# A change to a kernel

A Trainium2 kernel in raw Bass. Each change is traced through the code before it is run; then its result is given, and at the end why.

## The inputs

From the reference program:

~~~python
kernel_name = 'mk_gnn_resnorm_d2_gnn_r16_c739b2'
~~~

The reference program's inputs, by name, type and shape:

~~~text
x: float32 [6250, 256]
src: int32 [100000]
dst: int32 [100000]
edge_attr_64: float32 [100000, 64]
L0_gnn_W1: float32 [320, 256]
L0_gnn_b1: float32 [256]
L0_gnn_W2: float32 [256, 256]
L0_gnn_b2: float32 [256]
L0_gnn_Wg: float32 [320, 256]
L0_gnn_bg: float32 [256]
L0_gnn_gamma: float32 [256]
L0_gnn_beta: float32 [256]
L1_gnn_W: float32 [256, 256]
L1_gnn_b: float32 [256]
~~~

## The kernel

This version passes the check below. Parts that the changes do not touch are left out, as marked.

~~~python
import math
from contextlib import ExitStack
import numpy as np
import concourse.bass as bass
import concourse.mybir as mybir
P = 128
GROUP = 512
TILES = 4
STEP = 2 * TILES
HOP_SLOTS = 4
HOT_TURNS = 4
HOP_STEP = HOP_SLOTS * TILES
CHUNK = 7
P_SLOTS = 4
EPS = 1e-5
DENSE = 124
# ... lines 17 to 22 left out
CODES = 5
PAIRED = 83
# ... lines 25 to 31 stand in the diff
MARGIN = 2
F32 = mybir.dt.float32
# ... lines 34 to 44 left out
class Dense:
    def __init__(self, nodes, edges, blocks):
        self.tiles = DENSE * TILES
        self.scale = nodes * (P / edges) ** 2
        self.lower = [math.floor(self.scale * max(n - SLACK, 0) ** 2) - 1 for n in range(self.tiles + 1)]
        self.upper = [math.ceil(self.scale * (n + SLACK) ** 2) + 1 for n in range(self.tiles + 1)]
# ... lines 51 to 55 left out
        for k in range(SEGMENTS):
            self.first.append(0 if k == 0 else min(u for u, (n, many, _) in enumerate(self.units)
                                                   if self.upper[n + many] >= self.span * k))
# ... lines 59 to 91 left out
    def complete(self, m):
# ... lines 93 to 110 left out
    def turns(self, groups):
        entry, step = self.shared, 0
        entry_ends, step_ends = [entry], [step]
        complete = [self.complete(m) for m in range(self.blocks - 2)]
        for _ in range(groups):
            can = sum(self.per_block for last in complete if last < entry) - step
            on_tensor, on_scalar = SCATTER_COST, 0
            while entry < self.entries and self.free_after(entry) * self.per_block <= step:
                on_tensor += self.tensor_cost(entry)
                on_scalar += self.scalar_cost(entry)
                if max(on_tensor - TENSOR_TURN, on_scalar - SCALAR_TURN) > 0:
                    on_tensor -= self.tensor_cost(entry)
                    break
                entry += 1
            step += min((TENSOR_TURN - int(on_tensor)) // STEP_COST, can)
            entry_ends.append(entry)
            step_ends.append(step)
        assert entry == self.entries and step == self.steps - 2 * self.per_block
        return entry_ends, step_ends
def share(first, last, part, parts):
    return range(first + (last - first) * part // parts, first + (last - first) * (part + 1) // parts)
def gnn_kernel(nc, x, src, dst, edge_attr, W1, b1, W2, b2, Wg, bg, gamma, beta, Wl, bl, out):
    N, H = x.shape
    E, DE = edge_attr.shape
    KC = H // P
    H2 = 2 * H
    NG = -(-E // GROUP)
    R = NG // 2
    HR = NG // HOP_SLOTS
    NT = NG * TILES
    OVERLAP = NG * GROUP - E
    NB = -(-N // P)
    NC = NB // CHUNK
    TAIL = N - (NB - 1) * P
    HD = H + 1
    HP = H + 2
    assert KC * P == H and 2 * DE == P and NG % HOP_SLOTS == 0 and R <= P and OVERLAP < GROUP
    assert H2 == 512 and HR > 2 and NC * CHUNK == NB and NB <= P and TAIL % 2 == 0
    EDGE_ROWS = 96
    assert EDGE_ROWS < R - 1
    plan = Dense(N, E, NB)
    ND, NE, NA, NM = plan.tiles, plan.entries, plan.tile_entries, plan.blocks
    SHARED = plan.shared
    tile_entries = [plan.tile_entries_of(e) for e in range(NE)]
    entry_of = [e for e in range(NE) for _ in tile_entries[e]]
    DR = DENSE // 2
    SPARSE = NG - DENSE
    WIDEST = max(width for _, _, width in RUNS)
    PITCH = plan.span + WIDEST
# ... lines 160 to 166 stand in the diff
    w_l_saved = nc.dram_tensor("w_l_saved", (P, KC * H), F32, kind="Internal").ap()
    counts_saved = nc.dram_tensor("counts_saved", (NM - BLOCKS, P, NB, P), F16, kind="Internal").ap()
    with ExitStack() as ctx:
        def sb(name, shape, dt=F32):
            return ctx.enter_context(nc.sbuf_tensor(name, shape, dt))
        def sem(name):
            return ctx.enter_context(nc.semaphore(name))
        banks = ctx.enter_context(nc.psum_tensor("banks", [P, 8, 512], F32))
        ARENA = 127296
        arena_at = (nc.sbuf_base + 31) // 32 * 32
        sb("arena", [P, (arena_at - nc.sbuf_base + ARENA) // 4 + 1])
# ... lines 178 to 236 left out
        hot_half = at("hot_half", 120064, [P, HOT_TURNS * TILES, P], F16)
# ... lines 238 to 250 left out
        place_f = sb("place_f", [P, 1])
        block_starts = sb("block_starts", [P, NB])
        pair = 2 * GROUP
        x3 = x3_room.rearrange("p (t n) -> p t n", n=H)
        assert 9 * pair <= (NB - 1) * H
# ... lines 256 to 269 left out
        base_rows, base_lo = (setup_room[:, 1536 + 2 * R * k:1536 + 2 * R * (k + 1)].rearrange(
            "p (s r) -> p s r", s=2) for k in range(2))
        base_i, base_lo_i = (setup_room[:, 2048 + 256 * k:2048 + 256 * k + 2 * R].bitcast(I32).rearrange(
            "p (s r) -> p s r", s=2) for k in range(2))
        covered = sb("covered", [P, 2])
        base_row = sb("base_row", [1, 2, R], I32)
        fits = sb("fits", [1, 1], I32)
        src_t = sb("src_t", [P, NT], I32)
        lo_t = sb("lo_t", [P, NT], BF16)
        low_c = sb("low_c", [P, ND])
# ... lines 280 to 287 stand in the diff
        eps = sb("eps", [P, 1])
        gathered = sb("gathered", [P, 2, TILES, H2])
# ... lines 290 to 294 left out
        hop_rows = start_room.bitcast(F16).rearrange("p (s j n) -> p s j n", s=HOP_SLOTS, j=TILES)
# ... lines 296 to 315 left out
        codes_ready column_cleared built strip_ready evac_done column_added
# ... lines 317 to 319 left out
        S = {n: sem(n) for n in names}
# ... lines 321 to 375 left out
        complete = [2 * math.ceil((math.ceil(E * math.sqrt(P * CHUNK * (c + 1) / N) / GROUP) + MARGIN) / 2)
                    for c in range(NC - 1)] + [NG]
        assert all(complete[c] < complete[c + 1] for c in range(NC - 1))
        EARLY = NC - 3
        begins = [g + 2 for g in complete]
# ... lines 381 to 391 left out
        assert all(g % 2 == 0 for g in upper_at) and stored_at[-1] <= NG - 4 and begins[NC - 2] + CHUNK < NG
# ... lines 393 to 400 stand in the diff
        late_blocks = list(range(KEPT_BLOCKS, NM)) + list(range(CHUNK * MIXED, KEPT_BLOCKS)) + list(range(CHUNK * MIXED))
        late_rows = [CHUNK * c + t for c in in_turn for t in range(CHUNK)]
        assert sorted(late_blocks) == list(range(NM)) and sorted(late_rows) == list(range(NB))
# ... lines 404 to 413 left out
        def plan_last():
            ends, halves = [STEPS_AHEAD], []
            for turn in range(SPARSE):
                tiles = 0
                while tiles < 2 and len(halves) < CHUNK * (NC - 1):
                    c = LAST[len(halves) // CHUNK]
                    if turn <= complete[c] - DENSE or dense_until(c) and (turn < 1 or late_done(ends[-2]) < dense_until(c)):
                        break
                    if tiles and ends[-1] < plan.steps:
# ... lines 423 to 425 left out
                ends.append(min(plan.steps, ends[-1] + (LAST_TURN - SCATTER_COST - LAST_COST * tiles) // STEP_COST))
            assert ends[SPARSE - 2] == plan.steps
            assert len(halves) == CHUNK * (NC - 1)
            return ends, halves + list(range(2 * SPARSE, 2 * SPARSE + NB - len(halves)))
# ... lines 430 to 474 left out
        def _(sp):
            def load_rows(to, of):
                sp.dma_start(to, of).then_inc(S["rows_loaded"], 16)
            def load_x(c):
                for rows, parts_of, tiles in chunk_pieces(c):
                    sp.dma_start(agg[parts_of, tiles, 0:H], by_block(x, rows)).then_inc(S[f"x_loaded{c}"], 16)
# ... lines 481 to 489 left out
            sp.wait_ge(S["agg_cleared"], 1)
            load_x(NC - 1)
            sp.wait_ge(S["w_copied"], 1)
            sp.dma_start(w_l_saved, w_l_store).then_inc(S["w_l_stored"], 16)
            sp.wait_ge(S["fits_known"], 1)
            sp.wait_ge(S["agg_cleared"], 2)
            for c in range(NC):
                for rows, parts_of, tiles in chunk_pieces(c):
                    sp.dma_start(x3[parts_of, tiles, :], by_block(x, rows)).then_inc(S[f"x3_moved{c}"], 16)
            def load_ea(i, s):
                g = 2 * i + s
                wait_count(sp, S["ea_split"], g - 1)
# ... lines 502 to 506 left out
                sp.dma_start(ea[:, s, :, :], rows.rearrange("(p j) d -> p j d", j=TILES)).then_inc(
                    S[f"ea_loaded{s}"], 16)
            def store_parts(k, c):
                sp.wait_ge(S[f"h{k}_part_ready"], parts_until(k, c))
                for rows, parts_of, tiles in chunk_pieces(c):
                    sp.dma_start(by_block(hop_table[k], rows), parts[parts_of, tiles, :]).then_inc(S[f"hop_stored{k}"], 16)
            def keep_x3(c):
                sp.wait_ge(S["node_rows"], rows_until(c))
                if c == NC - 1:
                    sp.wait_ge(S["node_work"], NODE_END - OWN_ROWS)
                sp.dma_start(by_block(x3_saved, whole_rows(c)), x3[:, CHUNK * c:CHUNK * (c + 1), :]).then_inc(
# ... lines 518 to 523 left out
            with sp.If(in_order):
# ... lines 525 to 537 left out
                for s in range(2):
                    load_ea(R - 1, s)
# ... lines 540 to 543 left out
            with sp.Else():
                for s in range(2):
                    load_ea(0, s)
                load_edges(1, R - 1)
                for s in range(2):
                    load_ea(R - 1, s)
# ... lines 550 to 553 left out
            for m in range(KEPT_BLOCKS):
                j = m % BLOCKS
                sp.wait_ge(S["evac_done"], plan.complete(m) + 1)
                sp.wait_ge(S["column_added"], added(plan.complete(m) + 1))
                sp.dma_start(counts_saved[m], counts[:, 0:NB, P * j:P * (j + 1)]).then_inc(S[f"counts_kept{j}"], 16)
            for c in in_turn:
                store_parts(1, c)
            def load_x3(q):
                c = LAST[q]
                sp.wait_ge(S[f"x3_moved{c}"], 16 * (chunk_copies(c) + KEPT))
                if q < NC - 1:
                    wait_count(sp, S[f"y_stored{q % 2}"], 16 * (q // 2))
# ... lines 566 to 572 stand in the diff
            for kept in range(BLOCKS):
                sp.wait_ge(S[f"counts_kept{kept}"], 16 * (KEPT_BLOCKS // BLOCKS))
            loaded = 0
            for i in range(KEPT_BLOCKS):
                if i == 0:
                    sp.wait_ge(S["part_free"], NC)
                elif i < RING:
                    sp.wait_ge(S["h1_multiplied"], BLOCKS)
                else:
# ... lines 582 to 584 left out
                    sp.wait_ge(S["h1_multiplied"], BLOCKS + i - RING + 1)
                wait_count(sp, S[f"counts_back{i % RING}"], 16 * (i // RING))
                sp.dma_start(ring[:, i % RING, :, :], counts_saved[late_blocks[BLOCKS + i]]).then_inc(
# ... lines 588 to 592 left out
            for j in range(RING):
                sp.wait_ge(S[f"counts_back{j}"], 16 * len(range(j, KEPT_BLOCKS, RING)))
            for q in range(loaded, NC):
                load_x3(q)
            for s in range(2):
                sp.wait_ge(S[f"y_stored{s}"], 16 * sum(chunk_copies(LAST[q]) for q in range(s, NC, 2)))
        @block.gpsimd
        def _(pool):
# ... lines 601 to 622 left out
            def gather(table, rows, slots, first, done, free, each, g):
                n = g - first
                wait_count(pool, S[free], each * (n - slots + 1))
                for j in range(TILES):
                    c = TILES * g + j
                    pool.indirect_dma_start(
                        out=rows[:, n % slots, j, :], out_offset=None, in_=table[:, :],
                        in_offset=bass.IndirectOffsetOnAxis(ap=src_t[:, c:c + 1], axis=0),
                    ).then_inc(S[f"{done}{n % slots}"], 16)
# ... lines 632 to 647 left out
            for g in range(NG):
                if g >= 3:
                    lower_msg(g - 3)
                gather(p_table, gathered, 2, 0, "p_gathered", "gate_added", 2, g)
# ... lines 652 to 659 stand in the diff
        @block.tensor
        def _(pe):
# ... lines 662 to 698 left out
            def spread_bases():
# ... lines 700 to 702 left out
                nc.tensor.transpose(banks[0:1, 4, 2 * P:2 * P + R], span_max[0:R, :], ident[0:R, 0:R]).then_inc(
# ... lines 704 to 818 left out
            def build(e):
                of = plan.banks_of(e)
                wait_count(pe, S["evac_done"], plan.last_in_banks(e) + 1)
# ... lines 822 to 835 left out
            with pe.If(in_order):
                edge_steps(scatter, False)
                pe.wait_ge(S["hidden_ready"], KC * NG)
                pe.wait_ge(S["gate_added"], 2 * NG)
# ... lines 840 to 843 left out
            def multiply(m, b):
                if b == 0:
                    pe.wait_ge(S["evac_done"], plan.complete(m) + 1)
                    pe.wait_ge(S["column_added"], added(plan.complete(m) + 1))
                    wait_count(pe, S["h0_dense_added"], m - 1)
                if m == 0 and b % CHUNK == 0:
                    pe.wait_ge(S["h0_part_ready"], parts_until(0, b // CHUNK))
                last = nc.tensor.matmul(banks[:, 4 + m % 2, 0:H2], counts[:, b, P * (m % BLOCKS):P * (m % BLOCKS + 1)],
# ... lines 852 to 858 stand in the diff
                m, b = late_blocks[i], late_rows[place_in] if i < BLOCKS else place_in
                if i < BLOCKS:
                    if step == 0:
                        pe.wait_ge(S["evac_done"], NE)
# ... lines 863 to 865 left out
                else:
                    slot, loads = (i - BLOCKS) % RING, (i - BLOCKS) // RING + 1
# ... lines 868 to 874 stand in the diff
                last = nc.tensor.matmul(banks[:, late_bank(i), 0:H2], pairs_of, parts[:, b, :], start=place_in == 0,
# ... lines 876 to 878 left out
                elif i == BLOCKS - 1 and place_in == 2 * CHUNK - 1:
                    last.then_inc(S["part_free"], 1)
            def scatter_hop(k, turn, j):
                if j == 0:
                    pe.wait_ge(S[f"h{k}_gathered{turn % HOP_SLOTS}"], 16 * TILES * (turn // HOP_SLOTS + 1))
# ... lines 884 to 887 left out
                for half in range(2):
                    last = nc.tensor.matmul(banks[:, bank_of_turn(k, turn), 0:H], hot_half[:, turn % HOT_TURNS * TILES + j, :],
                                            hop_rows[:, turn % HOP_SLOTS, j, H * half:H * (half + 1)],
# ... lines 891 to 893 left out
            def turn_h(n):
                c = LAST[n // CHUNK]
                if n % CHUNK == 0:
                    wait_count(pe, S["h1_agg_added"], complete[c] - DENSE)
# ... lines 898 to 915 left out
            def hop(k):
                ends = late_ends if k else step_ends
                if k == 0:
                    for e in range(SHARED):
                        build(e)
# ... lines 921 to 927 stand in the diff
                                build(e)
                        if k == 1 and place_in % 4 == 0:
                            last_stage(2 * turn + place_in // 4)
                        for step in share(ends[turn], ends[turn + 1], place_in, PLACES):
                            if k == 0:
                                multiply(step // NB, step % NB)
                            else:
# ... lines 935 to 947 stand in the diff
                    def add_block(b, first, final):
# ... lines 949 to 954 left out
                    add_block(0, True, False)
# ... lines 956 to 962 stand in the diff
                    pe.wait_ge(S[f"h{k}_slow_hot"], g * NB + w + 1)
                    for j in range(TILES):
                        of = rows_of(j)
                        for n, rows in enumerate(of):
                            last = nc.tensor.matmul(banks[:, 6, 0:H], spread_by[:, j, :], rows, start=j == 0 and n == 0,
                                                    stop=j == TILES - 1 and n == len(of) - 1)
                    last.then_inc(S[f"h{k}_slow_scattered"], 1)
                pe.wait_ge(S[f"h{k}_slow_added"], (g + 1) * NB + 1)
            def hop_anywhere(k):
                if k == 0:
# ... lines 973 to 979 stand in the diff
                    pe.sem_inc(S["h1_multiplied"], NM)
# ... lines 981 to 994 stand in the diff
                    for half in range(2 * SPARSE):
# ... lines 996 to 1001 left out
            for half in range(2 * SPARSE, last_half):
                last_stage(half)
        @block.scalar
        def _(act):
# ... lines 1006 to 1101 left out
            def upper_rows(c):
# ... lines 1103 to 1107 left out
                nc.scalar.activation(parts[:, tiles, 0:H], agg[:, tiles, 0:H], ACT.Copy, scale=UPPER).then_inc(
# ... lines 1109 to 1113 left out
            with act.If(in_order):
                for g in range(-4, 2):
                    step(g // 2, g % 2)
                with act.Fori(1, begins[1] // 2) as i:
                    for s in range(2):
                        step(i, s)
                for g in range(begins[1], NG):
                    if g in upper_at:
                        upper_rows(upper_at.index(g))
# ... lines 1123 to 1127 left out
            with act.Else():
                over_groups(act, lambda i, s: step(i, s, False), -4, NG)
                act.wait_ge(S["agg_added"], NG)
# ... lines 1131 to 1134 left out
            def upper_hop_rows(c):
                tiles = slice(CHUNK * c, CHUNK * (c + 1))
                act.wait_ge(S[f"scaled{c}"], CHUNK)
# ... lines 1138 to 1144 stand in the diff
            def load_base(e):
                coming.append(act.value_load(code_base_i[0:1, e:e + 1], min_val=0, max_val=plan.span))
            def evacuate(e):
                if e + 1 < NE:
# ... lines 1149 to 1156 left out
                wait_count(act, S["evac_done"], e)
                if e == SHARED:
                    act.wait_ge(S["column_added"], SHARED)
                if k:
                    act.wait_ge(S["h0_multiplied"], BLOCKS * (k - 1) + plan.touches(e) + 1)
                    for j in range(plan.touches(e) + 1):
                        act.wait_ge(S[f"counts_kept{j}"], 16 * k)
                nc.scalar.copy(in_blocks_of(e, coming.pop(0) + shared, width - shared), product_of(e, int(shared))).then_inc(
                    S["evac_done"], 1)
            load_base(0)
            for e in range(NE):
                evacuate(e)
            for c in in_turn:
# ... lines 1170 to 1208 left out
        def _(dve):
            done = [0]
            def then(instruction):
                done[0] += 1
                instruction.then_inc(S["self_dve"], 1)
                dve.wait_ge(S["self_dve"], done[0])
# ... lines 1215 to 1235 left out
            nc.vector.tensor_reduce(span_max[0:R, :], span_f[0:R, :], AX.X, ALU.max).then_inc(S["rows_made"], 1)
# ... lines 1237 to 1351 left out
            def decide():
# ... lines 1353 to 1356 left out
                nc.vector.scalar_tensor_tensor(out=fits[:, :], in0=widest, scalar=float(P), in1=agrees, op0=ALU.is_lt,
                                               op1=ALU.mult)
                for k in range(SEGMENTS):
                    for e, end, firsts in plan.pieces(k):
                        nc.vector.tensor_scalar(some[:, e:end], expected[:, firsts], plan.span * float(k), 0.0, ALU.subtract,
                                                ALU.max)
                then(nc.vector.tensor_scalar(outside, agrees, -1.0, 1.0, ALU.mult, ALU.add))
                then(nc.vector.tensor_scalar(some[:, 0:NE], some[:, 0:NE], float(plan.span), outside, ALU.min, ALU.mult))
                then(nc.vector.scalar_tensor_tensor(out=code_base[0:1, :], in0=code_base[0:1, :], scalar=agrees,
                                                    in1=some[:, 0:NE], op0=ALU.mult, op1=ALU.add))
                nc.vector.tensor_copy(code_base_i, code_base[:, :]).then_inc(S["fits_known"], 1)
            def split_rows():
                dve.wait_ge(S["base_turned"], 1)
                nc.vector.tensor_copy(base_i, banks[:, 4, 0:2 * R].rearrange("p (s r) -> p s r", s=2))
                then(nc.vector.tensor_reduce(widest, banks[0:1, 4, 2 * P:2 * P + R], AX.X, ALU.max))
                for c in range(NC - 1):
                    later = banks[0:1, 4, 0:2 * R].rearrange("p (s r) -> p s r", s=2)[:, :, complete[c] // 2:R]
                    then(nc.vector.tensor_reduce(least_base, later, AX.X, ALU.min))
                    then(nc.vector.tensor_single_scalar(too_low[:, 2 * c:2 * c + 2], least_base,
                                                        float(P * CHUNK * (c + 1)), ALU.is_lt))
# ... lines 1377 to 1381 left out
                nc.vector.tensor_single_scalar(first_row[:, :].rearrange("p (r s) -> p r s", s=2), by_pair, place[:, 0:1],
# ... lines 1383 to 1390 stand in the diff
                nc.vector.tensor_tensor(w_e_lo[:, :], w_e[:, :], w_e_hi[:, :].bitcast(F32), ALU.subtract).then_inc(
# ... lines 1392 to 1452 left out
            def message(turn, s, g):
                wait_count(dve, S["scattered"], g - 1)
                for half in range(2):
                    dve.wait_ge(S["core_done"], 2 * g + half + 1)
                    dve.wait_ge(S["gate_ready"], 2 * g + half + 1)
                    nc.vector.tensor_tensor(msg_of(msg, s, half), banks[:, 4 + half, :].rearrange("p (j n) -> p j n", j=2),
                                            gate[:, 2 * half:2 * half + 2, :], ALU.mult).then_inc(S["msg_ready"], 1)
# ... lines 1460 to 1470 left out
            def add_window(turn, s, g):
# ... lines 1472 to 1478 left out
                row = dve.value_load(at, min_val=0, max_val=NB - 1)
                dve.wait_ge(S["scattered"], end)
                wait_count(dve, S["agg_added"], adds_until(g))
                for later, takes in ((0, first_row), (1, next_row)):
                    where = block_of(agg, row + later, HD)
# ... lines 1484 to 1486 left out
            def add_anywhere(turn, s, g):
                with dve.Fori(0, NB) as w:
# ... lines 1489 to 1494 left out
                    where = block_of(agg, w, HD)
                    nc.vector.tensor_tensor(where, where, banks[:, 6, 0:HD], ALU.add).then_inc(S["slow_added"], 1)
# ... lines 1497 to 1588 left out
            def lower_rows(k, c, tiles):
                dve.wait_ge(S[f"h{k}_part_upper"], parts_until(k, c))
                nc.vector.scalar_tensor_tensor(out=parts[:, tiles, H:H2], in0=agg[:, tiles, 0:H], scalar=UPPER,
                                               in1=parts[:, tiles, 0:H], op0=ALU.mult, op1=ALU.subtract).then_inc(
                    S[f"h{k}_part_ready"], tiles.stop - tiles.start)
            def lower_chunk(k, c):
                lower_rows(k, c, slice(CHUNK * c, CHUNK * (c + 1)))
            def node_in_edges(g, place_in):
                for c in range(NC - 1):
                    if begins[c] <= g < begins[c + 1]:
                        if g == begins[c] and place_in == 0:
                            dve.wait_ge(S["agg_added"], adds_until(complete[c]))
# ... lines 1601 to 1642 left out
            def add_column(e):
# ... lines 1644 to 1649 left out
                wait_count(dve, S["evac_done"], e)
                wait_count(dve, S["column_added"], e)
                where = counts[:, :, ds(first_of.pop(e), 1)].rearrange("p b c -> p (b c)")
                nc.vector.tensor_tensor(where, where, strips[:, e % STRIPS, :], ALU.add).then_inc(S["column_added"], 1)
            in_order = dve.value_load(fits[0:1, 0:1], min_val=0, max_val=1)
            with dve.If(in_order):
                for g in range(-4, 2):
                    step_in_order(g // 2, g % 2)
                with dve.Fori(1, begins[0] // 2) as i:
                    for odd in range(2):
                        step_in_order(i, odd)
                for g in range(begins[0], NG + 2):
                    step_in_order(g // 2, g % 2)
                dve.wait_ge(S["agg_added"], adds_until(NG))
                lower_chunk(0, EARLY)
                node_stage(NC - 1, 0, NODE_PIECES + 2 * OWN_ROWS)
                dve.wait_ge(S["node_work"], NODE_END)
                for c in range(EARLY + 1, NC):
                    lower_chunk(0, c)
            with dve.Else():
                dve.sem_inc(S["slow_added"], 1)
                over_groups(dve, step_anywhere, -4, NG + 2)
                dve.wait_ge(S["agg_added"], NG)
# ... lines 1673 to 1676 left out
                for c in range(NC):
                    lower_chunk(0, c)
                dve.sem_inc(S["column_added"], SHARED)
            dve.wait_ge(S["node_work"], NODE_END)
            nc.vector.tensor_tensor(dinv_square[:, :], dinv[:, :], dinv[:, :], ALU.mult).then_inc(S["dinv_squared"], 1)
            def scale_row(t):
# ... lines 1683 to 1691 stand in the diff
                                        wide[:, 0:P].unsqueeze(1).to_broadcast([P, TILES, P]),
                                        lo_t[:, t:t + TILES].unsqueeze(2).to_broadcast([P, TILES, P]),
                                        ALU.is_equal).then_inc(S[f"h{k}_hot_ready"], 1)
# ... lines 1695 to 1708 stand in the diff
                m, bank = (late_blocks[i], late_bank(i)) if k else (i, 4 + i % 2)
                dve.wait_ge(S[f"h{k}_multiplied"], i + 1)
                dve.wait_ge(S[f"h{k}_agg_added"], max(1, agg_seen[0]))
                for half, done in ((0, "dense_half"), (1, "dense_added")):
                    rows, product = agg[:, m, 0:H], banks[:, bank, H * half:H * (half + 1)]
                    if half:
                        dve.wait_ge(S[f"h{k}_dense_half"], i + 1)
                    scale = 1.0 / UPPER if m < NM - 2 else covered[:, m - NM + 2:m - NM + 3]
                    last = nc.vector.scalar_tensor_tensor(out=rows, in0=product, scalar=scale, in1=rows, op0=ALU.mult,
                                                          op1=ALU.add)
                    last.then_inc(S[f"h{k}_{done}"], 1)
            def logit_rows(n):
# ... lines 1721 to 1725 left out
                nc.vector.scalar_tensor_tensor(out=logit_rows_t[:, n % 4, :], in0=banks[:, logit_bank(n), 0:H],
                                               scalar=dinv[:, t:t + 1], in1=bias_l, op0=ALU.mult,
# ... lines 1728 to 1745 left out
            def finish(q):
# ... lines 1747 to 1753 left out
                nc.vector.tensor_tensor(last_shift[:, of], last_less[:, of], last_scale[:, of], ALU.mult).then_inc(
                    S["y_shift"], 1)
                dve.wait_ge(S["y_shift"], q + 1)
                for j in range(1, CHUNK, 2):
                    n = CHUNK * q + j
                    nc.vector.tensor_scalar(rows[:, j, :], rows[:, j, :], last_scale[:, n:n + 1], last_shift[:, n:n + 1],
                                            ALU.mult, ALU.add).then_inc(S["y_ready_dve"], 1)
            def last_stage(half):
# ... lines 1762 to 1766 left out
                at_chunk(finish, half, 4, 2 * SPARSE)
            def hop(k):
                ends = late_ends if k else step_ends
                if k == 0:
# ... lines 1771 to 1775 left out
                        if e:
                            add_column(e - 1)
# ... lines 1778 to 1784 stand in the diff
                                for a in tile_entries[e]:
                                    make_codes(a + CODES_AHEAD)
                        if place_in == 1:
                            hot_hop(k, turn + HOT_TURNS - 1)
                        if place_in == PLACES // 2:
                            add_hop(k, turn - 1)
                            agg_seen[0] = turn
                        if k == 1 and place_in % 4 == 2:
                            last_stage(2 * turn + place_in // 4)
                    if turn and k == 0:
                        for m in range(ends[turn - 1] // NB, ends[turn] // NB):
                            add_dense(0, m)
                            dve.wait_ge(S["h0_dense_added"], m + 1)
                            scale_row(m)
                    if turn and k == 1:
# ... lines 1800 to 1837 stand in the diff
                    dve.wait_ge(S["far_signed"], 3 * n + 1)
                    nc.vector.tensor_copy(place_f[:, :], column(src_t, TILES * g + j)).then_inc(S["far_signed"], 1)
                    dve.wait_ge(S["far_signed"], 3 * n + 2)
                    nc.vector.tensor_scalar(far, far, place_f[:, 0:1], None, ALU.mult).then_inc(S["far_ready"], 1)
# ... lines 1842 to 1844 left out
                    with dve.Fori(0, NB) as b:
                        dve.wait_ge(S["far_free"], NB * n + b + 1)
                        nc.vector.tensor_scalar(low_hot[0][:, :], banks[:, 5, 0:P], place[:, 0:1], column(block_starts, b),
                                                ALU.add, ALU.is_equal).then_inc(S["far_hot"], 1)
# ... lines 1849 to 1855 stand in the diff
                with dve.Fori(0, NB) as w:
                    dve.wait_ge(S[hop_of + "slow_added"], g * NB + w + 1)
# ... lines 1858 to 1862 left out
                    where = block_of(agg, w, H)
                    nc.vector.scalar_tensor_tensor(out=where, in0=banks[:, 6, 0:H], scalar=scale, in1=where, op0=ALU.mult,
                                                   op1=ALU.add).then_inc(S[hop_of + "slow_added"], 1)
                dve.wait_ge(S[hop_of + "slow_added"], (g + 1) * NB + 1)
            def hop_anywhere(k):
# ... lines 1868 to 1877 stand in the diff
                if k == 0:
                    for t in range(NB):
                        scale_row(t)
                    for c in in_turn:
                        lower_chunk(1, c)
                else:
                    for half in range(2 * SPARSE):
# ... lines 1885 to 1895 left out
            for half in range(2 * SPARSE, last_half):
# ... lines 1897 to 1912 left out
~~~

## The check

Each version is built for the chip and then run in the instruction-level simulator with its race detector on. The run must end, and the outputs must be finite and agree with the reference within bounds. A version can fail by a data race, a semaphore race, a deadlock, NaN or inf, wrong values, a read of memory that it has not written, or a refusal by the build. The simulator fills memory that was never written with NaN and refuses most reads of bytes that still belong to an earlier tile. The race detector takes semaphore waits and drains, with what follows from them, as order. Queue order serves between TensorE's matmuls and transposes, except in the row-tile case below; on another engine it does not order a compute instruction's write after an earlier compute instruction's read, whatever the distance. It also counts as data races, when nothing orders them, two engines on one PSUM bank and 32-partition quadrant, reads included; two matmuls from different row tiles of one tiling mode into one bank and quadrant; and two Pool instructions in which different Q7 cores both read or both write the same 16 partitions, the cores being counted from each operand's start partition. A wait on an engine's compute instruction covers its earlier compute instructions. Most reads of SBUF or PSUM bytes last written under another tensor's name are refused, padding included.

## Change 1, to the kernel above

~~~diff
--- before.py
+++ after.py
@@ -25,7 +25,7 @@
 CODES_AHEAD = CODES - 2
 STRIPS = 6
 PLACES = 8
-STEP_COST, SCATTER_COST, TENSOR_TURN, SCALAR_TURN = 21, 100, 650, 650
+STEP_COST, SCATTER_COST, TENSOR_TURN, SCALAR_TURN = 21, 100, 575, 600
 LAST_COST, LAST_TURN, STEPS_AHEAD, SPREAD_FROM = 130, 500, 110, 14
 RING = 3
 UPPER = 2048.0
@@ -160,7 +160,11 @@
     assert DENSE % 2 == 0 and (RUN + 1) * P < 2048 and plan.first[0] == 0 and SHARED < plan.first[1]
     assert all((end - first) % many == 0 for first, end, many, _ in plan.runs)
     assert all(w * NB <= 512 or w % 2 == 0 and w * NB <= 1024 for _, _, w in RUNS)
-    entry_ends, step_ends = plan.turns(SPARSE)
+    NF = NM - 2
+    FIRST = [min(g for g in range(0, DENSE, 2) if plan.upper[TILES * (g + 2)] >= P * NF), DENSE]
+    TURNS = [NG - FIRST[0], SPARSE]
+    EXTRA = FIRST[1] - FIRST[0]
+    entry_ends, step_ends = plan.turns(TURNS[0])
     p_table = nc.dram_tensor("p_table", (N, H2), F32, kind="Internal").ap()
     hop_table = [nc.dram_tensor(f"hop_table{k}", (N, H2), F16, kind="Internal").ap() for k in range(2)]
     x3_saved = nc.dram_tensor("x3_saved", (NB * P, H), F32, kind="Internal").ap()
@@ -280,8 +284,8 @@
         code_c = sb("code_c", [P, NA])
         first_row = sb("first_row", [P, NG])
         next_row = sb("next_row", [P, NG])
-        first_of_hop = sb("first_of_hop", [P, SPARSE])
-        next_of_hop = sb("next_of_hop", [P, SPARSE])
+        first_of_hop = sb("first_of_hop", [P, TURNS[0]])
+        next_of_hop = sb("next_of_hop", [P, TURNS[0]])
         agg = sb("agg", [P, NB + 1, HP])
         dinv = sb("dinv", [P, NB])
         dinv_square = sb("dinv_square", [P, NB])
@@ -393,8 +397,12 @@
         def rows_until(c):
             return CHUNK * (c + 1) - (c == NC - 1) * OWN_ROWS
         MIXED = (NM - 1) // CHUNK
-        in_turn = [c for c in range(NC) if c != MIXED] + [MIXED]
-        assert MIXED * CHUNK <= NM - 2 and complete[MIXED] > DENSE >= complete[MIXED - 1]
+        in_turn = [c for c in range(NC - 1) if c != MIXED] + [MIXED, NC - 1]
+        assert MIXED * CHUNK <= NF < MIXED * CHUNK + CHUNK and complete[MIXED] > DENSE and complete[MIXED - 1] <= FIRST[0]
+        def lowered_at(c):
+            passed = min(t for t in range(TURNS[0]) if step_ends[t + 1] >= (NF - 1) * NB + CHUNK * (c + 1))
+            built_by = min(t for t in range(TURNS[0]) if entry_ends[t + 1] == NE)
+            return max(passed, built_by) + 2
         LAST = [2, 3, 0, 4, 1, 5, NC - 1]
         assert sorted(LAST) == list(range(NC)) and LAST[-1] == NC - 1
         KEPT_BLOCKS = NM - BLOCKS
@@ -566,7 +574,7 @@
                 else:
                     sp.wait_ge(S["h1_multiplied"], NM)
                 sp.dma_start(last_rows(q), by_block(x3_saved, whole_rows(c))).then_inc(S[f"x3_moved{c}"], 16)
-            sp.wait_ge(S["h0_multiplied"], NM)
+            sp.wait_ge(S["evac_done"], NE)
             sp.wait_ge(S["w_l_stored"], 16)
             sp.dma_start(w_l_turned.rearrange("p k n -> p (k n)"), w_l_saved).then_inc(S["final_loaded"], 16)
             sp.dma_start(bias_l, bl.partition_broadcast(P)).then_inc(S["final_loaded"], 16)
@@ -652,8 +660,8 @@
             for g in range(NG - 3, NG):
                 lower_msg(g)
             pool.wait_ge(S["hop_stored0"], 16 * all_copies)
-            for g in range(DENSE, NG):
-                gather(hop_table[0], hop_rows, HOP_SLOTS, DENSE, "h0_gathered", "h0_scattered", 1, g)
+            for g in range(FIRST[0], NG):
+                gather(hop_table[0], hop_rows, HOP_SLOTS, FIRST[0], "h0_gathered", "h0_scattered", 1, g)
             pool.wait_ge(S["hop_stored1"], 16 * all_copies)
             for g in range(DENSE, NG):
                 gather(hop_table[1], hop_rows, HOP_SLOTS, DENSE, "h1_gathered", "h1_scattered", 1, g)
@@ -852,7 +860,7 @@
                                         parts[:, b, :], start=b == 0, stop=b == NB - 1)
                 if b == NB - 1:
                     last.then_inc(S["h0_multiplied"], 1)
-                elif m == NM - 1 and b % CHUNK == CHUNK - 1:
+                elif m == NF - 1 and b % CHUNK == CHUNK - 1:
                     last.then_inc(S["part_free"], 1)
             def multiply_late(step):
                 i, place_in = late_step(step)
@@ -868,7 +876,7 @@
                     if place_in == 0:
                         pe.wait_ge(S[f"counts_back{slot}"], 16 * loads)
                         if i < BLOCKS + 2:
-                            pe.wait_ge(S["h0_dense_added"], NM)
+                            pe.wait_ge(S["h0_dense_added"], NF)
                         else:
                             pe.wait_ge(S["h1_dense_added"], i - 1)
                     pairs_of = ring[:, slot, b, :]
@@ -921,7 +929,7 @@
                 else:
                     for step in range(STEPS_AHEAD):
                         multiply_late(step)
-                for turn in range(SPARSE):
+                for turn in range(TURNS[k]):
                     for place_in in range(PLACES):
                         if k == 0:
                             for e in share(entry_ends[turn], entry_ends[turn + 1], place_in, PLACES):
@@ -935,13 +943,9 @@
                                 multiply_late(step)
                         if place_in % 2:
                             scatter_hop(k, turn, place_in // 2)
-                if k == 0:
-                    for b in range(NB):
-                        multiply(NM - 2, b)
-                        multiply(NM - 1, b)
             def gather_far(k, g):
                 for j in range(TILES):
-                    n = TILES * (DENSE * k + g) + j
+                    n = TILES * (FIRST[0] * k + g) + j
                     pe.wait_ge(S["far_ready"], n + 1)
                     nc.tensor.matmul(banks[:, 5, 0:P], ones[:, :], hot[:, TILES, :], start=True, stop=True).then_inc(
                         S["far_spread"], 1)
@@ -956,7 +960,7 @@
                     with pe.Fori(1, NB - 1) as b:
                         add_block(b, False, False)
                     add_block(NB - 1, False, True)
-                pe.wait_ge(S["far_copied"], TILES * (DENSE * k + g) + TILES)
+                pe.wait_ge(S["far_copied"], TILES * (FIRST[0] * k + g) + TILES)
             def scatter_everywhere(k, g, spread_by, rows_of):
                 pe.sem_inc(S["slow_begun"], 1)
                 with pe.Fori(0, NB) as w:
@@ -973,7 +977,7 @@
                     pe.sem_inc(S["h0_multiplied"], NM)
                     pe.sem_inc(S["part_free"], NC - 1)
                 pe.wait_ge(S[f"h{k}_part_ready"], NB)
-                with pe.Fori(0, DENSE) as g:
+                with pe.Fori(0, FIRST[k]) as g:
                     gather_far(k, g)
                     scatter_everywhere(k, g, hot, lambda j: [far_rows[:, j, :]])
                 if k == 1:
@@ -981,14 +985,14 @@
                     pe.sem_inc(S["part_free"], 1)
                 def scatter_near(i, n):
                     pe.wait_ge(S[f"h{k}_gathered{n}"], 16 * TILES * (i + 1))
-                    scatter_everywhere(k, DENSE + HOP_SLOTS * i + n, hot_half,
+                    scatter_everywhere(k, FIRST[k] + HOP_SLOTS * i + n, hot_half,
                                        lambda j: [hop_rows[:, n, j, H * half:H * (half + 1)] for half in range(2)])
                     pe.sem_inc(S[f"h{k}_scattered"], 1)
-                with pe.Fori(0, SPARSE // HOP_SLOTS) as i:
+                with pe.Fori(0, TURNS[k] // HOP_SLOTS) as i:
                     for n in range(HOP_SLOTS):
                         scatter_near(i, n)
-                for n in range(SPARSE % HOP_SLOTS):
-                    scatter_near(SPARSE // HOP_SLOTS, n)
+                for n in range(TURNS[k] % HOP_SLOTS):
+                    scatter_near(TURNS[k] // HOP_SLOTS, n)
                 if k == 1:
                     pe.wait_ge(S["h1_agg_added"], SPARSE)
                     pe.wait_ge(S["h1_dense_added"], NM)
@@ -1138,7 +1142,7 @@
                 if c < NC - 1:
                     act.wait_ge(S["part_free"], c + 1)
                 else:
-                    act.wait_ge(S["h0_multiplied"], NM)
+                    act.wait_ge(S["h0_multiplied"], NF)
                 nc.scalar.activation(parts[:, tiles, 0:H], agg[:, tiles, 0:H], ACT.Copy, scale=UPPER).then_inc(
                     S["h1_part_upper"], CHUNK)
             coming = []
@@ -1383,8 +1387,12 @@
                                                ALU.is_le)
                 then(nc.vector.tensor_single_scalar(next_row[:, :].rearrange("p (r s) -> p r s", s=2), by_pair,
                                                     place[:, 0:1], ALU.is_gt))
-                nc.vector.tensor_single_scalar(first_of_hop[:, :], first_row[:, DENSE:NG], 1.0 / UPPER, ALU.mult)
-                nc.vector.tensor_single_scalar(next_of_hop[:, :], next_row[:, DENSE:NG], 1.0 / UPPER, ALU.mult)
+                for row, takes, of in ((NF, first_of_hop, first_row), (NF - 1, next_of_hop, next_row)):
+                    then(nc.vector.tensor_single_scalar(takes[:, :], of[:, FIRST[0]:NG], 1.0 / UPPER, ALU.mult))
+                    by_group = takes[:, 0:EXTRA].rearrange("p (r s) -> p r s", s=2)
+                    bases = banks[:, 4, 0:2 * R].rearrange("p (s r) -> p r s", s=2)[:, FIRST[0] // 2:DENSE // 2, :]
+                    nc.vector.scalar_tensor_tensor(out=by_group, in0=bases, scalar=float(P * row), in1=by_group,
+                                                   op0=ALU.is_ge, op1=ALU.mult)
             def split_weights():
                 dve.wait_ge(S["setup_loaded"], 16 * SETUP_LOADS)
                 then(nc.vector.tensor_copy(w_e_hi[:, :], w_e[:, :]))
@@ -1683,9 +1691,9 @@
                 nc.vector.tensor_scalar(agg[:, t, 0:H], agg[:, t, 0:H], dinv_square[:, t:t + 1], None, ALU.mult).then_inc(
                     S[f"scaled{t // CHUNK}"], 1)
             def hot_hop(k, turn):
-                if turn >= SPARSE:
+                if turn >= TURNS[k]:
                     return
-                t = TILES * (DENSE + turn)
+                t = TILES * (FIRST[k] + turn)
                 wait_count(dve, S[f"h{k}_scattered"], turn - HOT_TURNS + 1)
                 first = turn % HOT_TURNS * TILES
                 nc.vector.tensor_tensor(hot_half[:, first:first + TILES, :],
@@ -1695,14 +1703,14 @@
             def add_hop(k, turn):
                 if turn < 0:
                     return
-                g = DENSE + turn
+                g, column_of = FIRST[k] + turn, FIRST[k] - FIRST[0] + turn
                 row = dve.value_load(base_row[0:1, g % 2, g // 2:g // 2 + 1], min_val=0, max_val=NB - 1)
                 dve.wait_ge(S[f"h{k}_scattered"], turn + 1)
                 wait_count(dve, S[f"h{k}_agg_added"], turn)
                 for later, takes in ((0, first_of_hop), (1, next_of_hop)):
                     where = block_of(agg, row + later, H)
                     last = nc.vector.scalar_tensor_tensor(out=where, in0=banks[:, bank_of_turn(k, turn), 0:H],
-                                                          scalar=takes[:, turn:turn + 1], in1=where, op0=ALU.mult,
+                                                          scalar=takes[:, column_of:column_of + 1], in1=where, op0=ALU.mult,
                                                           op1=ALU.add)
                 last.then_inc(S[f"h{k}_agg_added"], 1)
             def add_dense(k, i):
@@ -1778,7 +1786,7 @@
                     add_column(SHARED - 1)
                 for turn in range(HOT_TURNS - 1):
                     hot_hop(k, turn)
-                for turn in range(SPARSE):
+                for turn in range(TURNS[k]):
                     for place_in in range(PLACES):
                         if k == 0:
                             for e in share(entry_ends[turn], entry_ends[turn + 1], place_in, PLACES):
@@ -1800,38 +1808,35 @@
                         for i in range(late_done(ends[turn - 1]), late_done(ends[turn])):
                             add_dense(1, i)
                     if k == 0:
-                        for c in range(MIXED + 1, NC - 1):
-                            if turn == complete[c] - DENSE:
+                        for c in range(MIXED, NC - 1):
+                            if turn == complete[c] - FIRST[0]:
                                 dve.wait_ge(S["h0_agg_added"], turn)
-                                for t in range(CHUNK * c, CHUNK * (c + 1)):
+                                for t in range(max(NF, CHUNK * c), CHUNK * (c + 1)):
                                     scale_row(t)
-                add_hop(k, SPARSE - 1)
-                agg_seen[0] = SPARSE
+                        for c in in_turn[:-1]:
+                            if turn == lowered_at(c):
+                                lower_chunk(1, c)
+                add_hop(k, TURNS[k] - 1)
+                agg_seen[0] = TURNS[k]
                 if k == 1:
                     for i in range(late_done(ends[SPARSE - 1]), NM):
                         add_dense(1, i)
                     return
-                for m in range(ends[SPARSE - 1] // NB, NM - 2):
+                for m in range(ends[TURNS[0] - 1] // NB, NF):
                     add_dense(0, m)
                     dve.wait_ge(S["h0_dense_added"], m + 1)
                     scale_row(m)
-                dve.wait_ge(S["h0_agg_added"], SPARSE)
+                dve.wait_ge(S["h0_agg_added"], TURNS[0])
                 for t in range(CHUNK * (NC - 1), NB):
                     scale_row(t)
-                for c in in_turn[:-2]:
-                    lower_chunk(1, c)
-                for m in range(NM - 2, NM):
-                    add_dense(0, m)
-                dve.wait_ge(S["h0_dense_added"], NM)
-                for t in range(NM - 2, CHUNK * (MIXED + 1)):
-                    scale_row(t)
-                for c in in_turn[-2:]:
-                    lower_chunk(1, c)
+                for c in in_turn:
+                    if c == NC - 1 or lowered_at(c) >= TURNS[0]:
+                        lower_chunk(1, c)
             agg_seen = [0]
             def gather_far(k, g):
                 far = hot[:, TILES, :]
                 for j in range(TILES):
-                    n = TILES * (DENSE * k + g) + j
+                    n = TILES * (FIRST[0] * k + g) + j
                     if j:
                         dve.wait_ge(S["far_spread"], n)
                     nc.vector.tensor_scalar(far, ident[:, :], -1.0, None, ALU.mult).then_inc(S["far_signed"], 1)
@@ -1849,7 +1854,7 @@
                         dve.wait_ge(S["far_gathered"], NB * n + b + 1)
                         dve.sem_inc(S["far_free"], 1)
                     nc.vector.tensor_single_scalar(far_rows[:, j, :], banks[:, 4, 0:H], 1.0 / UPPER, ALU.mult).then_inc(S["far_copied"], 1)
-                dve.wait_ge(S["far_copied"], TILES * (DENSE * k + g) + TILES)
+                dve.wait_ge(S["far_copied"], TILES * (FIRST[0] * k + g) + TILES)
             def add_everywhere(k, g, spread_by, scale):
                 hop_of = f"h{k}_"
                 dve.sem_inc(S["slow_begun"], 1)
@@ -1868,10 +1873,10 @@
                 dve.sem_inc(S[f"h{k}_slow_added"], 1)
                 if k == 0:
                     dve.sem_inc(S["far_free"], 1)
-                with dve.Fori(0, DENSE) as g:
+                with dve.Fori(0, FIRST[k]) as g:
                     gather_far(k, g)
                     add_everywhere(k, g, hot, 1.0)
-                with dve.Fori(DENSE, NG) as g:
+                with dve.Fori(FIRST[k], NG) as g:
                     add_everywhere(k, g, hot_half, 1.0 / UPPER)
                     dve.sem_inc(S[f"h{k}_agg_added"], 1)
                 dve.sem_inc(S[f"h{k}_dense_added"], NM)
~~~

### Trace

1. The hunks, in order.
 - Constants: `TENSOR_TURN, SCALAR_TURN` become 575, 600, which feeds `plan.turns`.
 - Plan: new `NF = NM - 2`, `FIRST`, `TURNS`, `EXTRA`. Hop 0 now starts at group `FIRST[0]`, hop 1 at `DENSE`.
 - `first_of_hop`, `next_of_hop`: widened to `TURNS[0]` columns.
 - `in_turn` reordered, new `lowered_at`, new asserts.
 - SP: the wait before `w_l_turned` and `bias_l` changes from `h0_multiplied` NM to `evac_done` NE.
 - Pool: hop 0 gathers start at `FIRST[0]`.
 - PE: `part_free` on block NF-1, late wait on `h0_dense_added` NF, turn counts, the two final blocks removed, far indices.
 - ACT: last chunk waits on `h0_multiplied` NF.
 - DVE setup: `first_of_hop`, `next_of_hop` scaled, then their first EXTRA columns masked by bases in bank 4.
 - DVE hop: `hot_hop`, `add_hop` column, scaling and lowering moved into the turns, tail rewritten.
 - Anywhere path: loop bounds follow `FIRST[k]` and `TURNS[k]`.

2. Sizes. `LAST` holds chunks 0 to 5 and `NC - 1`, and `sorted(LAST) == list(range(NC))`, so NC = 7 and NB = 49. `EDGE_ROWS < R - 1` with EDGE_ROWS = 96 gives R at least 98, and `R <= P` gives R at most 128. DENSE = 124, so DENSE // 2 = 62. `FIRST[0]` is even, being drawn from `range(0, DENSE, 2)`, and less than 124. EXTRA is therefore even and at least 2.

3. Lower end of `FIRST[0]`. The new assert demands `complete[MIXED - 1] <= FIRST[0]` and `MIXED * CHUNK <= NF`. `complete[c]` is at least MARGIN = 2 plus a positive term rounded up to even, so it is at least 4 for any c. `FIRST[0] // 2` is thus at least 2. N lies in 6145 to 6272 for NB = 49. With MIXED at least 2, `complete[1]` is about 0.53 of the groups plus 2, above 100, so `FIRST[0] // 2` is above 50.

4. Widened tiles: 2 x EXTRA x 4 bytes, at most a few hundred bytes of SBUF for each partition. Growth is small, and the sum cannot be formed from the printed lines.

5. SP wait. Could `bias_l` or `w_l_turned` land on strips still read by `add_column`? Before this line SP runs `for c in in_turn: store_parts(1, c)`, and the last one waits for the full `h1_part_ready`. The last chunk is lowered in the DVE tail, after all hop 0 column adds, and its ACT half waits for `h0_multiplied` NF. The weaker wait is backed by those. Closed.

6. Pool and column index. Hop 0 turn t is group `FIRST[0] + t` and slot t % 4. `add_hop` uses column `FIRST[k] - FIRST[0] + turn`, which is turn for k = 0 and EXTRA + turn for k = 1. The last hop 1 column is EXTRA + SPARSE - 1 = TURNS[0] - 1. In range.

7. Block masks. A group in [FIRST[0], DENSE) must add only to blocks NF and up, since lower ones come through dense counts. The base block counts if base >= 128 NF, the next if base >= 128 (NF - 1). The two tuples state exactly that. The arithmetic intent holds.

8. The operands of that mask. The output is `takes[:, 0:EXTRA].rearrange("p (r s) -> p r s", s=2)`, of shape [128, EXTRA // 2, 2], r in dim 1 and s in dim 2. The input is `banks[:, 4, 0:2 * R].rearrange("p (s r) -> p s r", s=2)[:, FIRST[0] // 2:DENSE // 2, :]`. The rearrange gives [128, 2, R], s in dim 1 with size 2. Is the slice on the r dimension?

9. It is not. The slice `FIRST[0] // 2:62` stands in dim 1, whose valid indices are 0 and 1, and its start is above 50. `split_rows` takes the same view for `later` and slices it `[:, :, complete[c] // 2:R]`, with r in dim 2. So the new access names rows of an axis of two that do not exist.

10. Could a lenient slice rescue it? If clamped, dim 1 is empty, against EXTRA // 2 >= 1 in `by_group`. If unclamped, the shape is [128, EXTRA // 2, R] with R at least 98, against [128, EXTRA // 2, 2] for `out` and `in1`. Neither reading gives equal shapes, and an unclamped start of 50 x R elements or more is past the 2R columns and past the 512 of the bank. For the shapes to match, the view would have to be r before s. No printed line makes it so, and the expression is evaluated in Python while the kernel is being built, on every schedule.

11. The neighbouring order: `then(...)` waits for the scaled `takes` before the mask reads it, so the in-place multiply is ordered. PSUM is read only through `in0`, one tensor input, as the Trainium skill's PSUM page requires for VectorE. Only the shape is wrong.

12. Lowering in turns. `lower_chunk(1, c)` inside the loop waits on `h1_part_upper`, counted in `in_turn` order, where MIXED = 2 would follow 3, 4 and 5. `lowered_at(2)` uses step (NF-1)·49 + 21 and `lowered_at(5)` step (NF-1)·49 + 42. A turn has at most (575 - 100) // 21 = 22 steps, so chunk 2 might be lowered a turn before 3 to 5, or before `scale_row(NF - 1)`. If both fall at or past TURNS[0], or `built_by` dominates, the order is kept. The cost lines are left out, so this stays possible, not shown.

13. Late banks. `multiply_late` can now start before the last `add_hop` has read its bank. `late_bank` and `bank_of_turn` are left out, so nothing is claimed. For i >= BLOCKS, `h0_dense_added` NF equals the new number of hop 0 dense adds. That count agrees.

14. Anywhere path. PE and DVE both loop `FIRST[k]` far groups and then the rest, `TURNS[k]` in number. The far index `FIRST[0] * k + g` continues after hop 0's FIRST[0] groups. Counts agree.

15. Weighing. The slice of steps 8 to 10 is met while the instruction stream is being made, before any simulation, and does not depend on the plan. The lowering order of step 12 is only possible and would come later. The forecast is that the builder stops on the slice index or on mismatched operand shapes in `scalar_tensor_tensor`.

Verdict before the run: the build refuses it (chance of passing: 4 in 100).

### Result

The version failed with a data race.

~~~text
RaceCondition: Single-core race (core 0)
WRITE(parts_79) without proper synchronization with prior op READ(parts_79) that updates hop_stored1 to 80, but this WRITE only waited on hop_stored1 >= 0. The prior op is SDMA packets on HWDGE queue of SP (qSPDynamicHW) engines 0,1,2,3,4,5,6,7,8,9,10,11,12,13,14,15 (#256 on engine 0).
Prior Instruction I-576 :  SP DMACopy wait:S[h1_part_ready]>=35 out=[dt.float16@hop_table1_set+2293760:[[512, 128], [65536, 7], [1, 512]]] in=[dt.float16@parts_79_set+17920:[[25088, 128], [512, 7], [1, 512]]] queue=qSPDynamicHW mode=Copy oob_is_err=True cce_op=AluOpType.bypass single_packet=False ant_dge_precooked=True  update:S[hop_stored1]+=16
Current Instruction I-51082 : DVE TensorScalarPtr out=[dt.float16@parts_79_set+18176:[[25088, 128], [512, 7], [1, 256]]] in=[dt.float32@agg_set+9030:[[12900, 128], [258, 7], [1, 256]], 2048, dt.float16@parts_79_set+17920:[[25088, 128], [512, 7], [1, 256]]] op0=AluOpType.mult reverse0=False op1=AluOpType.subtract reverse1=False apply_transpose=False is_tensor_scalar_addr=False is_scalar_tensor_tensor=True is_tensor_tensor_scan=False negate_second_output=False  update:S[h1_part_ready]+=7
~~~

## Trying a fix

Step 12 names it: MIXED was lowered before chunk 5 (tile 17920/512 = 35), which brought `h1_part_ready` to 35 early, so SP's fifth store (`hop_stored1` 80) read `parts` before the write. `lowered_at` must never let a chunk pass one that stands before it in `in_turn`.

~~~diff
--- before.py
+++ after.py
@@ -401,5 +401,6 @@
         assert MIXED * CHUNK <= NF < MIXED * CHUNK + CHUNK and complete[MIXED] > DENSE and complete[MIXED - 1] <= FIRST[0]
         def lowered_at(c):
-            passed = min(t for t in range(TURNS[0]) if step_ends[t + 1] >= (NF - 1) * NB + CHUNK * (c + 1))
+            furthest = max(in_turn[:in_turn.index(c) + 1])
+            passed = min(t for t in range(TURNS[0]) if step_ends[t + 1] >= (NF - 1) * NB + CHUNK * (furthest + 1))
             built_by = min(t for t in range(TURNS[0]) if entry_ends[t + 1] == NE)
             return max(passed, built_by) + 2
~~~

The running maximum makes the turns nondecreasing along `in_turn`, and equal turns and the tail keep that order, so a count of 35 again includes chunk 5. MIXED is only delayed, by a turn or so, which cannot strand its wait on `scaled` rows. The remaining risk is a fault that the first one hid, above all in the late banks, whose choice is left out. Chance of passing: 77 in 100.

The patched version passed the check.

The run confirms that `lowered_at` made non-decreasing along `in_turn` removes the race; the patched version was not run on a chip. It cures the fault and keeps the change, giving up only the earlier lowering of MIXED. The forecast's "by a turn or so" is a guess at left-out lines: they hold the costs that set `step_ends`. The feared fault in the late banks did not show.

## Why change 1 failed

The rule comes from the code: a cumulative count short of the total says that a given chunk is done only if the chunks counted before it, and it, are the ones produced first; here producer and consumer must share one order. SP runs `for c in in_turn: store_parts(1, c)`, while `lowered_at(c)` grew with c, and the write waits on nothing from the store. Before the change the tail lowered `in_turn[:-2]`, then `in_turn[-2:]`, which was that order. A chip would be harmed: `hop_table[1]` could receive stale lower halves.

The trace in hindsight. Steps 9, 10 and 15 went wrong, and so did "Only the shape is wrong" in step 11. They made a build refusal on `[:, FIRST[0] // 2:DENSE // 2, :]` all but certain, yet the program was built and ran until the race, and the patched version passed with that statement left alone. The slice is quoted correctly, so a rule that these steps assumed on views, slices or operand shapes is false; neither run shows which.

Step 12 reached the real place but left it as "possible, not shown" and named no consumer. `store_parts` with `parts_until(k, c)` was printed. Its own numbers were nearly enough: `complete[2]` exceeds 124 for every NG of at least 196, so the assert on `complete[MIXED - 1]` keeps MIXED at 2 or below. The thresholds of MIXED and chunk 5 then lie at least 21 steps apart, against at most 22 steps in a turn. Only a full turn of 22 steps that crosses both thresholds, a late `built_by` or the tail could hide the inversion. Its other worry, MIXED lowered before `scale_row(NF - 1)`, is not what the message shows. The patched version moves MIXED's threshold up to chunk 5's, (NF - 1) × NB + 42, which is still 7 steps short of that block's end. The `+ 2` leaves one further turn of steps to cover them, because the scaling in a turn reaches only to `ends[turn]`; the size of that turn rests on left-out costs.

To carry over. When a change schedules each chunk's production by a computed turn, check that the turns are non-decreasing in the very order in which a consumer counts a shared cumulative semaphore, and that chunks with equal turns are taken in that order too. A consumer that waits for the full total does not need this.
